# A change to a kernel

A Trainium2 kernel in raw Bass. Each change is traced through the code before it is run; then its result is given, and at the end why.

## The inputs

From the reference program:

~~~python
kernel_name = 'mk_dlrm_tower_d1_rec_r8_ab68e7'
~~~

The reference program's inputs, by name, type and shape:

~~~text
dense_ctx: float32 [2048, 16]
ids: int32 [2048, 39]
tbl_0: float32 [1000, 16]
tbl_1: float32 [125000, 16]
tbl_2: float32 [12500, 16]
tbl_3: float32 [125000, 16]
tbl_4: float32 [12500, 16]
tbl_5: float32 [12500, 16]
tbl_6: float32 [1000, 16]
tbl_7: float32 [12500, 16]
tbl_8: float32 [1250, 16]
tbl_9: float32 [125000, 16]
tbl_10: float32 [1000, 16]
tbl_11: float32 [125000, 16]
tbl_12: float32 [1250, 16]
tbl_13: float32 [1000, 16]
tbl_14: float32 [125000, 16]
tbl_15: float32 [1250, 16]
tbl_16: float32 [12500, 16]
tbl_17: float32 [1000, 16]
tbl_18: float32 [125000, 16]
tbl_19: float32 [1250, 16]
tbl_20: float32 [12500, 16]
tbl_21: float32 [125000, 16]
tbl_22: float32 [12500, 16]
tbl_23: float32 [125000, 16]
tbl_24: float32 [1000, 16]
tbl_25: float32 [1000, 16]
tbl_26: float32 [1250, 16]
tbl_27: float32 [125000, 16]
tbl_28: float32 [1000, 16]
tbl_29: float32 [12500, 16]
tbl_30: float32 [125000, 16]
tbl_31: float32 [125000, 16]
tbl_32: float32 [125000, 16]
tbl_33: float32 [125000, 16]
tbl_34: float32 [12500, 16]
tbl_35: float32 [12500, 16]
tbl_36: float32 [12500, 16]
tbl_37: float32 [12500, 16]
tbl_38: float32 [1250, 16]
W_top1: float32 [272, 512]
b_top1: float32 [512]
W_top2: float32 [512, 256]
b_top2: float32 [256]
W_top3: float32 [256, 1]
L0_rec_W0: float32 [128, 1521, 1]
L0_rec_W1: float32 [128, 4992, 1]
~~~

## The kernel

This version passes the check below.

~~~python
import concourse.bass as bass
from concourse import mybir
from contextlib import ExitStack
B, F, D = 2048, 39, 16
H = 128
P = 128
F1 = F + 1
PARTS = 3
SH = 3
R = SH * F
NSHIFT = (F + 1) // 2
J = -(-NSHIFT // SH)
TILES = B // P
NB = 512
BPT = P * D // NB
CB = 2 * BPT
GROUPS = TILES // 2
CHUNKS = CB * GROUPS
BB = NB // D
C4 = NB // P
HALF = P // 2
HB = HALF // D
RB = 2 * P // D
SROWS = F + SH * J - 1
SPLIT = (0, 2, 4, 6)
FULL = (1, 3, 5)
NS, NF = len(SPLIT), len(FULL)
M1, M2 = 4, 2
DK = D + 1
KS = 2 * 32 + DK
def build(nc, ids, tables, w0a, w0b, w1t, wt1, wt2, wt3, b2, dstack, consts, out):
    f32, f32r, bf16, i32 = mybir.dt.float32, mybir.dt.float32r, mybir.dt.bfloat16, mybir.dt.int32
    ALU, ACT = mybir.AluOpType, mybir.ActivationFunctionType
    with ExitStack() as ctx:
        def sb(name, shape, dt=f32):
            return ctx.enter_context(nc.sbuf_tensor(name, shape, dt))
        def pb(name, shape, dt=f32):
            return ctx.enter_context(nc.psum_tensor(name, shape, dt))
        def sem(name):
            return ctx.enter_context(nc.semaphore(name))
        scratch = nc.dram_tensor("shifted", (2, SROWS, P * D), f32).ap()
        idx = sb("idx", [P, TILES, F], i32)
        rows = sb("rows", [P, 2, F, D])
        rest = sb("rest", [P, D, F])
        parts = sb("parts", [P, D, PARTS, F], bf16)
        xT = sb("xT", [R, 2, P, D], bf16)
        sh = sb("sh", [R, 2, J, NB])
        pairs = sb("pairs", [R, 2, NF, NB])
        pairs_hi = sb("pairs_hi", [R, 2, NS, NB], f32r)
        pairs_lo = sb("pairs_lo", [R, 2, NS, NB], f32r)
        h_sb = sb("h_sb", [H, NB])
        hT = sb("hT", [P, C4, H])
        xd = sb("xd", [P, 2, C4, F1, HB])
        g_sb = sb("g_sb", [H, F1, P])
        w0x = sb("w0x", [R, 2, J, H])
        w0 = sb("w0", [R, J, H])
        w0_hi = sb("w0_hi", [R, J, H], f32r)
        w0_lo = sb("w0_lo", [R, J, H], f32r)
        w1 = sb("w1", [H, F, H])
        wt1_sb = sb("wt1_sb", [P, 2, M1 * P])
        ds = sb("ds", [KS, B], f32r)
        wds = sb("wds", [KS, M1 * P], f32r)
        wt2_sb = sb("wt2_sb", [P, M1, M2 * P])
        wt3_sb = sb("wt3_sb", [P, M2])
        b2_sb = sb("b2_sb", [P, M2])
        z = sb("z", [H, 2, P])
        u1 = sb("u1", [P, M1, P])
        u2 = sb("u2", [P, M2, P])
        y = sb("y", [1, 2, P])
        OX, OI, OM = R, R + F, R + F + P
        cst = sb("cst", [P, OM + HB])
        cb = sb("cb", [P, OM], bf16)
        select = cb[0:R, 0:R]
        unpart = cb[0:R, OX:OX + F]
        ident16 = cb[:, OI:OI + P]
        ident = cst[:, OI:OI + P]
        own = cst[:, OM:OM + HB]
        raw = g_sb[0:KS, 0:(B + M1 * P) // P, :].rearrange("k a b -> k (a b)")
        pa = pb("pa", [P, 2, NB])
        pp = pb("pp", [P, 2, NB])
        ph = pb("ph", [H, NB])
        pg = pb("pg", [H, 2, NB])
        pm = pb("pm", [P, NB])
        pm16 = pm[0:R, :].bitcast(bf16).rearrange("r (d b) -> r d b", b=P)
        s_ids = [sem("s_ids0"), sem("s_ids1")]
        s_gather = [sem("s_gather0"), sem("s_gather1")]
        s_const, s_w0, s_w1, s_mlpw = sem("s_const"), sem("s_w0"), sem("s_w1"), sem("s_mlpw")
        s_dense = sem("s_dense")
        s_setup = sem("s_setup")
        s_split = sem("s_split")
        s_wr = sem("s_wr")
        s_sh = [[sem(f"s_sh{b}_{j}") for j in range(J)] for b in range(2)]
        s_tr, s_xT = sem("s_tr"), sem("s_xT")
        s_a = sem("s_a")
        s_pairs, s_main = sem("s_pairs"), sem("s_main")
        s_hi, s_lo = sem("s_hi"), sem("s_lo")
        s_h, s_hTp, s_hT = sem("s_h"), sem("s_hTp"), sem("s_hT")
        s_xp, s_xd = sem("s_xp"), sem("s_xd")
        s_g, s_ga = sem("s_g"), sem("s_ga")
        s_z2, s_z1c, s_z2c = sem("s_z2"), sem("s_z1c"), sem("s_z2c")
        s_mlp, s_act = sem("s_mlp"), sem("s_act")
        s_out = sem("s_out")
        block = ctx.enter_context(nc.Block())
        @block.sync
        def _(sp):
            sp.dma_start(idx[:, 0, :], ids[:, 0, :]).then_inc(s_ids[0], 16)
            sp.dma_start(idx[:, 1:TILES, :], ids[:, 1:TILES, :]).then_inc(s_ids[1], 16)
            sp.dma_start(cst[:, :], consts[:, :]).then_inc(s_const, 16)
            sp.dma_start(w0x[:, 0, :, :], w0a[:, :, :]).then_inc(s_w0, 16)
            sp.dma_start(w0x[:, 1, :, :], w0b[:, :, :]).then_inc(s_w0, 16)
            sp.dma_start(raw, dstack[:, :]).then_inc(s_dense, 16)
            sp.dma_start(w1[:, :, :], w1t[:, :, :]).then_inc(s_w1, 16)
            sp.dma_start(wt1_sb[:, :, :], wt1[:, :, :]).then_inc(s_mlpw, 16)
            sp.dma_start(wt2_sb[:, :, :], wt2[:, :, :]).then_inc(s_mlpw, 16)
            sp.dma_start(wt3_sb[:, :], wt3[:, :]).then_inc(s_mlpw, 16)
            sp.dma_start(b2_sb[:, :], b2[:, :]).then_inc(s_mlpw, 16)
            def store_rows(t, g, p):
                sp.wait_ge(s_gather[p], 16 * F * g + 16 * F)
                for r0, n in ((0, F), (F, SROWS - F)):
                    dst = scratch[p, r0:r0 + n, :].rearrange("f (b d) -> b f d", d=D)
                    sp.dma_start(dst, rows[:, p, 0:n, :]).then_inc(s_wr, 16)
                sp.wait_ge(s_wr, 32 * t + 32)
            def load_shifted(k, i, c, first):
                n = c % 2
                if not (first and c < 2):
                    sp.wait_ge(s_pairs, J * (k - 1))
                for j in range(J):
                    src = bass.AP(scratch.tensor,
                                  ((c // BPT) * SROWS + SH * j) * P * D + (c % BPT) * NB,
                                  [[P * D, F], [P * D, SH], [1, NB]])
                    sp.dma_start(sh[:, n, j, :], src).then_inc(s_sh[n][j], 16)
            def group(i, first):
                for c in range(CB):
                    if c % BPT == 0:
                        store_rows(2 * i + c // BPT, i, c // BPT)
                    load_shifted(CB * i + c, i, c, first)
            group(0, True)
            with sp.Fori(1, GROUPS) as i:
                group(i, False)
        @block.gpsimd
        def _(pool):
            for t in range(TILES):
                p = t % 2
                if t < 2:
                    pool.wait_ge(s_ids[t], 16)
                else:
                    pool.wait_ge(s_split, 4 * t - 4)
                    pool.wait_ge(s_wr, 32 * t - 32)
                for f in range(F):
                    pool.indirect_dma_start(rows[:, p, f, :], None, tables[f][:, :],
                                            bass.IndirectOffsetOnAxis(ap=idx[:, t, f:f + 1], axis=0)
                                            ).then_inc(s_gather[p], 16)
        @block.tensor
        def _(pe):
            def transposes(half):
                for e in range(D // 2):
                    last = nc.tensor.transpose(pm16[:, e, :], parts[:, half * (D // 2) + e, :, :]
                                               .rearrange("b a f -> b (a f)"), ident16)
                last.then_inc(s_tr, 1)
            def spread(c):
                cols = xT[:, c // BPT, (c % BPT) * BB:(c % BPT + 1) * BB, :].rearrange("r b d -> r (b d)")
                nc.tensor.matmul(pa[0:R, c % 2, :], select, cols, start=True, stop=True).then_inc(s_a, 1)
            def fields(c):
                for g in range(C4):
                    b0 = (c % BPT) * BB + g * (P // D)
                    cols = xT[:, c // BPT, b0:b0 + P // D, :].rearrange("r b d -> r (b d)")
                    last = nc.tensor.matmul(pm[:, g * F:(g + 1) * F], cols, unpart, start=True, stop=True)
                last.then_inc(s_xp, 1)
            def transpose_h():
                for g in range(C4):
                    last = nc.tensor.transpose(pm[:, g * P:(g + 1) * P], h_sb[:, g * P:(g + 1) * P], ident)
                last.then_inc(s_hTp, 1)
            def contract(c, rnd):
                for e in range(2):
                    g = 2 * rnd + e
                    for r in range(2):
                        s = slice(r * HALF, (r + 1) * HALF)
                        o = pg[:, r, 0:2 * HB * F1].rearrange("q (f e b) -> q f e b", e=2, b=HB)[:, :, e, :]
                        last = nc.tensor.matmul(o, hT[s, g, :], xd[s, c % 2, g, :, :], start=True, stop=True)
                last.then_inc(s_g, 1)
            def main(k, c, j):
                start, stop = j == 0, j == J - 1
                if j in SPLIT:
                    n = SPLIT.index(j)
                    pe.wait_ge(s_lo, NS * k + n + 1)
                    hi, lo = pairs_hi[:, c % 2, n, :], pairs_lo[:, c % 2, n, :]
                    nc.tensor.matmul(ph[:, :], w0_hi[:, j, :], hi, start=start, stop=False)
                    nc.tensor.matmul(ph[:, :], w0_lo[:, j, :], hi, start=False, stop=False)
                    last = nc.tensor.matmul(ph[:, :], w0_hi[:, j, :], lo, start=False, stop=stop)
                else:
                    pe.wait_ge(s_pairs, J * k + j + 1)
                    last = nc.tensor.matmul(ph[:, :], w0[:, j, :], pairs[:, c % 2, FULL.index(j), :],
                                            start=start, stop=stop)
                last.then_inc(s_main, 1)
            def cin2():
                for f in range(F):
                    last = nc.tensor.matmul(pm[:, 0:P], w1[:, f, :], g_sb[:, f, :], start=f == 0, stop=f == F - 1)
                last.then_inc(s_z2, 1)
            def mlp(t, part):
                if part == 0:
                    for m in range(M1):
                        o, w = pm[:, m * P:(m + 1) * P], slice(m * P, (m + 1) * P)
                        nc.tensor.matmul(o, wt1_sb[:, 0, w], z[:, 0, :], start=True, stop=False)
                        nc.tensor.matmul(o, wds[:, w], ds[:, bass.ts(t, P)], start=False, stop=False)
                        last = nc.tensor.matmul(o, wt1_sb[:, 1, w], z[:, 1, :], start=False, stop=True)
                elif part == 1:
                    for e in range(M2):
                        for a in range(M1):
                            last = nc.tensor.matmul(pm[:, e * P:(e + 1) * P], wt2_sb[:, a, e * P:(e + 1) * P],
                                                    u1[:, a, :], start=a == 0, stop=a == M1 - 1)
                else:
                    for a in range(M2):
                        last = nc.tensor.matmul(pm[0:1, 0:P], wt3_sb[:, a:a + 1], u2[:, a, :],
                                                start=a == 0, stop=a == M2 - 1)
                last.then_inc(s_mlp, 1)
            def slot(i, c, first, final):
                k, cc, t = CB * i + c, c % BPT, 2 * i + c // BPT
                k0, t0 = first and c == 0, first and c < BPT
                more = not (final and c >= BPT)
                if not k0:
                    pe.wait_ge(s_h, k)
                main(k, c, 0)
                if cc == 3 and more:
                    pe.wait_ge(s_xT, 2 * t + 3)
                    transposes(1)
                elif cc != 1 and not k0:
                    pe.wait_ge(s_xd, k)
                    if not first or c > BPT:
                        pe.wait_ge(s_act, 3 * (t - 1) + (cc - 1 if cc else 0))
                    transpose_h()
                main(k, c, 1)
                if cc == 1 and not t0:
                    pe.wait_ge(s_ga, 2 * BPT * t)
                    pe.wait_ge(s_xd, k)
                    cin2()
                elif cc == 1:
                    pe.wait_ge(s_xd, k)
                    transpose_h()
                elif cc == 3 and more:
                    pe.wait_ge(s_xT, 2 * t + 4)
                    pe.wait_ge(s_xd, k)
                    transpose_h()
                main(k, c, 2)
                if cc == 1 and not t0:
                    pe.wait_ge(s_z2c, t)
                    transpose_h()
                elif cc == 3 and more:
                    spread((c + 1) % CB)
                main(k, c, 3)
                if not k0:
                    pe.wait_ge(s_hT, k)
                fields(c)
                if not k0:
                    if not (first and c == 1):
                        pe.wait_ge(s_ga, 2 * (k - 1))
                    contract(c + 1, 0)
                main(k, c, 4)
                main(k, c, 5)
                if cc and not t0:
                    pe.wait_ge(s_xd, k + 1)
                    if cc == 1:
                        pe.wait_ge(s_z1c, t)
                    else:
                        pe.wait_ge(s_act, 3 * (t - 1) + cc - 1)
                    mlp(t - 1, cc - 1)
                main(k, c, 6)
                if cc != 2 and not (final and c >= CB - 2):
                    spread((c + 2) % CB)
                if not k0:
                    pe.wait_ge(s_ga, 2 * k - 1)
                    contract(c + 1, 1)
                if cc == 2 and more:
                    pe.wait_ge(s_split, 4 * t + 8)
                    pe.wait_ge(s_xd, k + 1)
                    if not t0:
                        pe.wait_ge(s_act, 3 * (t - 1) + 2)
                    transposes(0)
            pe.wait_ge(s_setup, 1)
            pe.wait_ge(s_split, 4)
            transposes(0)
            pe.wait_ge(s_xT, 1)
            transposes(1)
            pe.wait_ge(s_xT, 2)
            spread(0)
            spread(1)
            pe.wait_ge(s_setup, 8)
            for c in range(CB):
                if c == BPT:
                    pe.wait_ge(s_w1, 16)
                    pe.wait_ge(s_mlpw, 16 * 4)
                slot(0, c, True, False)
            with pe.Fori(1, GROUPS - 1) as i:
                for c in range(CB):
                    slot(i, c, False, False)
            for c in range(CB):
                slot(GROUPS - 1, c, False, True)
            k, t = CHUNKS, TILES
            pe.wait_ge(s_h, k)
            pe.wait_ge(s_xd, k)
            pe.wait_ge(s_act, 3 * (t - 1))
            transpose_h()
            pe.wait_ge(s_hT, k)
            pe.wait_ge(s_ga, 2 * (k - 1))
            contract(CB - 1, 0)
            pe.wait_ge(s_ga, 2 * k - 1)
            contract(CB - 1, 1)
            pe.wait_ge(s_ga, 2 * k)
            cin2()
            pe.wait_ge(s_z2c, t)
            mlp(t - 1, 0)
            for part in (1, 2):
                pe.wait_ge(s_act, 3 * (t - 1) + part)
                mlp(t - 1, part)
        @block.scalar
        def _(act):
            def copy(o, i):
                return nc.scalar.activation(o, i, ACT.Copy)
            def copy_xT(t, p, half):
                act.wait_ge(s_tr, 2 * t + half + 1)
                copy(xT[:, p, :, half * (D // 2):(half + 1) * (D // 2)], pm16.rearrange("r d b -> r b d")
                     ).then_inc(s_xT, 1)
            def split(t, g, p, step):
                if step == 0:
                    act.wait_ge(s_gather[p], 16 * F * g + 16 * F)
                    copy(parts[:, :, 0, :], rows[:, p, :, :].rearrange("b f d -> b d f")).then_inc(s_split, 1)
                else:
                    act.wait_ge(s_split, 4 * t + 2)
                    copy(parts[:, :, 1, :], rest[:, :, :]).then_inc(s_split, 1)
            def high(k, c, n, fresh):
                act.wait_ge(s_pairs, J * k + SPLIT[n] + 1)
                if not fresh:
                    act.wait_ge(s_main, J * (k - 2) + SPLIT[n] + 1)
                copy(pairs_hi[:, c % 2, n, :], pp[0:R, n % 2, :]).then_inc(s_hi, 1)
            def copy_h(k, fresh):
                act.wait_ge(s_main, J * k + J)
                if not fresh:
                    act.wait_ge(s_hTp, k)
                copy(h_sb[:, :], ph[:, :]).then_inc(s_h, 1)
            def copy_hT(k, fresh):
                act.wait_ge(s_hTp, k + 1)
                if not fresh:
                    act.wait_ge(s_g, 2 * k)
                copy(hT[:, :, :], pm[:, :].rearrange("p (g q) -> p g q", g=C4)).then_inc(s_hT, 1)
            def copy_g(k, c, rnd):
                act.wait_ge(s_g, 2 * k + rnd + 1)
                b0 = (c % BPT) * BB + rnd * RB
                copy(g_sb[:, :, b0:b0 + RB].rearrange("q f (r x) -> q r f x", r=2),
                     pg[:, :, 0:2 * HB * F1].rearrange("q r (f x) -> q r f x", f=F1)).then_inc(s_ga, 1)
            def copy_z1(t):
                act.wait_ge(s_ga, 2 * BPT * (t + 1))
                copy(z[:, 0, :], g_sb[:, F, :]).then_inc(s_z1c, 1)
            def copy_z2(t):
                act.wait_ge(s_z2, t + 1)
                copy(z[:, 1, :], pm[:, 0:P]).then_inc(s_z2c, 1)
            def mlp_out(t, p, part, early):
                act.wait_ge(s_mlp, 3 * t + part + 1)
                if part == 0:
                    last = nc.scalar.activation(u1.rearrange("p m b -> p (m b)"), pm[:, :], ACT.Relu)
                elif part == 1:
                    for e in range(M2):
                        last = nc.scalar.activation(u2[:, e, :], pm[:, e * P:(e + 1) * P], ACT.Relu,
                                                    bias=b2_sb[:, e:e + 1])
                else:
                    if not early:
                        act.wait_ge(s_out, 16 * t)
                    last = copy(y[:, p, :], pm[0:1, 0:P])
                last.then_inc(s_act, 1)
                if part == 2:
                    act.wait_ge(s_act, 3 * t + 3)
                    act.dma_start(out[bass.ts(t, P), :].rearrange("b a -> a b"), y[:, p, :]).then_inc(s_out, 16)
            def slot(i, c, first, final):
                k, cc, t = CB * i + c, c % BPT, 2 * i + c // BPT
                k0, t0 = first and c == 0, first and c < BPT
                more = not (final and c >= BPT)
                ahead = not (final and c == CB - 1)
                z1, z2 = cc == 1 and not t0, cc == 1 and not t0
                q, other = i + c // BPT, (c // BPT + 1) % 2
                if not k0:
                    copy_h(k - 1, first and c == 1)
                if cc == 3 and more:
                    copy_xT(t + 1, other, 0)
                if not (first and c < 2):
                    copy_g(k - 2, (c - 2) % CB, 1)
                if cc != 2:
                    high(k, c, 2, first and c < 2)
                if cc == 3 and more:
                    copy_xT(t + 1, other, 1)
                if cc != 1:
                    if not k0:
                        copy_hT(k - 1, first and c == 1)
                    high(k, c, 3, first and c < 2)
                    if not k0:
                        copy_g(k - 1, (c - 1) % CB, 0)
                    if ahead:
                        high(k + 1, c + 1, 0, first and c == 0)
                        high(k + 1, c + 1, 1, first and c == 0)
                    if cc and not t0:
                        mlp_out(t - 1, other, cc - 1, first)
                else:
                    if z1:
                        copy_z1(t - 1)
                    high(k, c, 3, first and c < 2)
                    if more:
                        split(t + 1, q, other, 0)
                    high(k + 1, c + 1, 0, False)
                    if more:
                        split(t + 1, q, other, 2)
                    high(k + 1, c + 1, 1, False)
                    high(k + 1, c + 1, 2, False)
                    if z2:
                        copy_z2(t - 1)
                    copy_hT(k - 1, first and c == 1)
                    if z1:
                        act.wait_ge(s_z1c, t)
                    copy_g(k - 1, (c - 1) % CB, 0)
                    if z1:
                        mlp_out(t - 1, other, 0, first)
            split(0, 0, 0, 0)
            split(0, 0, 0, 2)
            copy_xT(0, 0, 0)
            copy_xT(0, 0, 1)
            high(0, 0, 0, True)
            high(0, 0, 1, True)
            for c in range(CB):
                if c == 1:
                    act.wait_ge(s_setup, 8)
                if c == BPT:
                    act.wait_ge(s_mlpw, 16 * 4)
                slot(0, c, True, False)
            with act.Fori(1, GROUPS - 1) as i:
                for c in range(CB):
                    slot(i, c, False, False)
            for c in range(CB):
                slot(GROUPS - 1, c, False, True)
            k, t = CHUNKS, TILES
            copy_h(k - 1, False)
            copy_g(k - 2, CB - 2, 1)
            copy_hT(k - 1, False)
            copy_g(k - 1, CB - 1, 0)
            copy_g(k - 1, CB - 1, 1)
            copy_z1(t - 1)
            copy_z2(t - 1)
            for part in range(3):
                mlp_out(t - 1, 1, part, False)
            act.wait_ge(s_out, 16 * TILES)
        @block.vector
        def _(dve):
            def split(t, p, step):
                dve.wait_ge(s_split, 4 * t + step)
                if step == 1:
                    x = rows[:, p, :, :].rearrange("b f d -> b d f")
                    ins = nc.vector.tensor_tensor(rest[:, :, :], x, parts[:, :, 0, :], ALU.subtract)
                else:
                    ins = nc.vector.tensor_tensor(parts[:, :, 2, :], rest[:, :, :], parts[:, :, 1, :], ALU.subtract)
                ins.then_inc(s_split, 1)
            def pair(k, g, c, j, first):
                if j == 0:
                    dve.wait_ge(s_a, k + 1)
                dve.wait_ge(s_sh[c % 2][j], 16 * g + 16)
                if j in SPLIT:
                    n = SPLIT.index(j)
                    if not (first and c == 0 and n < 2):
                        dve.wait_ge(s_lo, NS * k + n - 1)
                    o = pp[0:R, n % 2, :]
                else:
                    if not (first and c < 2):
                        dve.wait_ge(s_main, J * (k - 2) + j + 1)
                    o = pairs[:, c % 2, FULL.index(j), :]
                nc.vector.tensor_tensor(o, pa[0:R, c % 2, :], sh[:, c % 2, j, :], ALU.mult).then_inc(s_pairs, 1)
            def low(k, c, n, first):
                dve.wait_ge(s_hi, NS * k + n + 1)
                if not (first and c < 2):
                    dve.wait_ge(s_main, J * (k - 2) + SPLIT[n] + 1)
                nc.vector.tensor_tensor(pairs_lo[:, c % 2, n, :], pp[0:R, n % 2, :], pairs_hi[:, c % 2, n, :].bitcast(f32),
                                        ALU.subtract).then_inc(s_lo, 1)
            def diagonal(k, c, early):
                dve.wait_ge(s_xp, k + 1)
                if not early:
                    dve.wait_ge(s_g, 2 * k - 2)
                x = pm[:, 0:C4 * F].rearrange("p (g f) -> p g f", g=C4).unsqueeze(3).to_broadcast([P, C4, F, HB])
                o = own.unsqueeze(1).unsqueeze(1).to_broadcast([P, C4, F, HB])
                nc.vector.tensor_tensor(xd[:, c % 2, :, 0:F, :], x, o, ALU.mult).then_inc(s_xd, 1)
            def chunk(i, c, first, final):
                k, t = CB * i + c, 2 * i + c // BPT
                g = (CB // 2) * i + c // 2
                cc = c % BPT
                more = not (final and c >= BPT)
                other = (c // BPT + 1) % 2
                pair(k, g, c, 0, first)
                pair(k, g, c, 1, first)
                if cc == 2 and more:
                    split(t + 1, other, 3)
                pair(k, g, c, 2, first)
                low(k, c, 0, first)
                pair(k, g, c, 3, first)
                if not (first and c == 0) and cc != 2:
                    diagonal(k - 1, (c - 1) % CB, first and c <= 2)
                pair(k, g, c, 4, first)
                low(k, c, 1, first)
                pair(k, g, c, 5, first)
                pair(k, g, c, 6, first)
                if cc == 2:
                    diagonal(k - 1, (c - 1) % CB, first and c <= 2)
                low(k, c, 2, first)
                if cc == 1 and more:
                    split(t + 1, other, 1)
                low(k, c, 3, first)
            dve.wait_ge(s_const, 16)
            nc.vector.tensor_copy(cb[:, :], cst[:, 0:OM]).then_inc(s_setup, 1)
            dve.wait_ge(s_w0, 32)
            nc.vector.tensor_tensor(w0[:, :, :], w0x[:, 0, :, :], w0x[:, 1, :, :], ALU.add).then_inc(s_setup, 1)
            dve.wait_ge(s_setup, 2)
            nc.vector.tensor_copy(w0_hi[:, :, :], w0[:, :, :]).then_inc(s_setup, 1)
            dve.wait_ge(s_setup, 3)
            nc.vector.tensor_tensor(w0_lo[:, :, :], w0[:, :, :], w0_hi[:, :, :].bitcast(f32), ALU.subtract
                                    ).then_inc(s_setup, 1)
            for p in range(2):
                nc.vector.tensor_copy(xd[:, p, :, :, :], own.unsqueeze(1).unsqueeze(1).to_broadcast([P, C4, F1, HB])
                                      ).then_inc(s_setup, 1)
            dve.wait_ge(s_dense, 16)
            nc.vector.tensor_copy(ds[:, :], raw[:, 0:B]).then_inc(s_setup, 1)
            nc.vector.tensor_copy(wds[:, :], raw[:, B:]).then_inc(s_setup, 1)
            dve.wait_ge(s_setup, 8)
            nc.vector.tensor_tensor(ds[64:KS, :], raw[64:KS, 0:B], ds[64:KS, :].bitcast(f32), ALU.subtract
                                    ).then_inc(s_setup, 1)
            nc.vector.tensor_tensor(wds[32:32 + DK, :], raw[32:32 + DK, B:], wds[32:32 + DK, :].bitcast(f32), ALU.subtract
                                    ).then_inc(s_setup, 1)
            dve.wait_ge(s_setup, 10)
            split(0, 0, 1)
            split(0, 0, 3)
            for c in range(CB):
                chunk(0, c, True, False)
            with dve.Fori(1, GROUPS - 1) as i:
                for c in range(CB):
                    chunk(i, c, False, False)
            for c in range(CB):
                chunk(GROUPS - 1, c, False, True)
            diagonal(CHUNKS - 1, CB - 1, False)
def constants():
    import numpy as np
    select = np.zeros((P, R), np.float32)
    unpart = np.zeros((P, F), np.float32)
    for a in range(PARTS):
        for f in range(F):
            select[a * F + f, SH * f:SH * f + SH] = 1.0
            unpart[a * F + f, f] = 1.0
    own = np.zeros((P, HB), np.float32)
    own[np.arange(P), (np.arange(P) % HALF) // D] = 1.0
    return np.ascontiguousarray(np.concatenate([select, unpart, np.eye(P, dtype=np.float32), own], axis=1))
def kernel(**inputs):
    import numpy as np
    import concourse.bacc as bacc
    from concourse.bass_utils import run_bass_kernel_spmd
    x = {n: np.asarray(a) for n, a in inputs.items()}
    w0 = x["L0_rec_W0"][:, :, 0].reshape(H, F, F)
    w0a = np.zeros((F, SH, J, H), np.float32)
    w0b = np.zeros((F, SH, J, H), np.float32)
    fs = np.arange(F)
    for shift in range(NSHIFT):
        j, s = divmod(shift, SH)
        q = (fs + shift) % F
        w0a[:, s, j, :] = w0[:, fs, q].T
        if shift:
            w0b[:, s, j, :] = w0[:, q, fs].T
    ids = x["ids"].reshape(TILES, BPT, 2, 2, 2, HB, F).transpose(0, 1, 2, 4, 3, 5, 6).reshape(TILES, P, F)
    dense = np.zeros((KS, B + M1 * P), np.float32)
    for o in range(0, KS, 32):
        dense[o:o + D, 0:B] = x["dense_ctx"].T
        dense[o + D, 0:B] = 1.0
        dense[o:o + D, B:] = x["W_top1"][2 * H:]
        dense[o + D, B:] = x["b_top1"]
    arrays = {
        "ids": np.ascontiguousarray(ids.transpose(1, 0, 2)),
        **{f"tbl_{f}": np.ascontiguousarray(x[f"tbl_{f}"]) for f in range(F)},
        "w0a": w0a.reshape(R, J, H), "w0b": w0b.reshape(R, J, H),
        "w1t": np.ascontiguousarray(x["L0_rec_W1"][:, :, 0].reshape(H, F, H).transpose(2, 1, 0)),
        "wt1": np.ascontiguousarray(x["W_top1"][0:2 * H].reshape(2, P, M1 * P).transpose(1, 0, 2)),
        "wt2": np.ascontiguousarray(x["W_top2"].reshape(M1, P, M2 * P).transpose(1, 0, 2)),
        "wt3": np.ascontiguousarray(x["W_top3"].reshape(M2, P).T),
        "b2": np.ascontiguousarray(x["b_top2"].reshape(M2, P).T),
        "dstack": dense,
        "consts": constants(),
    }
    nc = bacc.Bacc("TRN2", target_bir_lowering=False, num_devices=1)
    ap = {n: nc.dram_tensor(n, a.shape, mybir.dt.from_np(a.dtype), kind="ExternalInput").ap() for n, a in arrays.items()}
    out = nc.dram_tensor("out", (B, 1), mybir.dt.float32, kind="ExternalOutput").ap()
    build(nc, ap["ids"], [ap[f"tbl_{f}"] for f in range(F)], ap["w0a"], ap["w0b"], ap["w1t"], ap["wt1"],
          ap["wt2"], ap["wt3"], ap["b2"], ap["dstack"], ap["consts"], out)
    result = run_bass_kernel_spmd(nc, [arrays], core_ids=[0])
    return result.results[0]["out"]
~~~

## The check

Each version is built for the chip and then run in the instruction-level simulator with its race detector on. The run must end, and the outputs must be finite and agree with the reference within bounds. A version can fail by a data race, a semaphore race, a deadlock, NaN or inf, wrong values, a read of memory that it has not written, or a refusal by the build. The simulator fills memory that was never written with NaN and refuses most reads of bytes that still belong to an earlier tile.

## Change 1, to the kernel above

~~~diff
--- before.py
+++ after.py
@@ -46,13 +46,13 @@
         xT = sb("xT", [R, 2, P, D], bf16)
         sh = sb("sh", [R, 2, J, NB])
         pairs = sb("pairs", [R, 2, NF, NB])
+        raws = sb("raws", [R, NS, NB])
         pairs_hi = sb("pairs_hi", [R, 2, NS, NB], f32r)
         pairs_lo = sb("pairs_lo", [R, 2, NS, NB], f32r)
         h_sb = sb("h_sb", [H, NB])
         hT = sb("hT", [P, C4, H])
         xd = sb("xd", [P, 2, C4, F1, HB])
         g_sb = sb("g_sb", [H, F1, P])
-        w0x = sb("w0x", [R, 2, J, H])
         w0 = sb("w0", [R, J, H])
         w0_hi = sb("w0_hi", [R, J, H], f32r)
         w0_lo = sb("w0_lo", [R, J, H], f32r)
@@ -75,13 +75,14 @@
         ident16 = cb[:, OI:OI + P]
         ident = cst[:, OI:OI + P]
         own = cst[:, OM:OM + HB]
+        w0x = sh[:, 0, 0:4, :].rearrange("r a b -> r (a b)")[:, 0:2 * J * H].rearrange("r (u j h) -> r u j h", u=2, j=J)
         raw = g_sb[0:KS, 0:(B + M1 * P) // P, :].rearrange("k a b -> k (a b)")
         pa = pb("pa", [P, 2, NB])
-        pp = pb("pp", [P, 2, NB])
-        ph = pb("ph", [H, NB])
+        ph = pb("ph", [H, 2, NB])
         pg = pb("pg", [H, 2, NB])
         pm = pb("pm", [P, NB])
-        pm16 = pm[0:R, :].bitcast(bf16).rearrange("r (d b) -> r d b", b=P)
+        px = pb("px", [P, NB])
+        px16 = px[0:R, :].bitcast(bf16).rearrange("r (d b) -> r d b", b=P)
         s_ids = [sem("s_ids0"), sem("s_ids1")]
         s_gather = [sem("s_gather0"), sem("s_gather1")]
         s_const, s_w0, s_w1, s_mlpw = sem("s_const"), sem("s_w0"), sem("s_w1"), sem("s_mlpw")
@@ -122,6 +123,8 @@
                 sp.wait_ge(s_wr, 32 * t + 32)
             def load_shifted(k, i, c, first):
                 n = c % 2
+                if first and c == 0:
+                    sp.wait_ge(s_setup, 2)
                 if not (first and c < 2):
                     sp.wait_ge(s_pairs, J * (k - 1))
                 for j in range(J):
@@ -154,7 +157,7 @@
         def _(pe):
             def transposes(half):
                 for e in range(D // 2):
-                    last = nc.tensor.transpose(pm16[:, e, :], parts[:, half * (D // 2) + e, :, :]
+                    last = nc.tensor.transpose(px16[:, e, :], parts[:, half * (D // 2) + e, :, :]
                                                .rearrange("b a f -> b (a f)"), ident16)
                 last.then_inc(s_tr, 1)
             def spread(c):
@@ -164,13 +167,19 @@
                 for g in range(C4):
                     b0 = (c % BPT) * BB + g * (P // D)
                     cols = xT[:, c // BPT, b0:b0 + P // D, :].rearrange("r b d -> r (b d)")
-                    last = nc.tensor.matmul(pm[:, g * F:(g + 1) * F], cols, unpart, start=True, stop=True)
+                    last = nc.tensor.matmul(px[:, g * F:(g + 1) * F], cols, unpart, start=True, stop=True)
                 last.then_inc(s_xp, 1)
-            def transpose_h():
+            def transpose_h(k):
+                pe.wait_ge(s_h, k + 1)
                 for g in range(C4):
                     last = nc.tensor.transpose(pm[:, g * P:(g + 1) * P], h_sb[:, g * P:(g + 1) * P], ident)
                 last.then_inc(s_hTp, 1)
-            def contract(c, rnd):
+            def contract(k, c, rnd, fresh):
+                if not fresh:
+                    pe.wait_ge(s_ga, 2 * k + rnd)
+                if rnd == 0:
+                    pe.wait_ge(s_hT, k + 1)
+                    pe.wait_ge(s_xd, k + 1)
                 for e in range(2):
                     g = 2 * rnd + e
                     for r in range(2):
@@ -179,36 +188,40 @@
                         last = nc.tensor.matmul(o, hT[s, g, :], xd[s, c % 2, g, :, :], start=True, stop=True)
                 last.then_inc(s_g, 1)
             def main(k, c, j):
-                start, stop = j == 0, j == J - 1
+                start, stop, o = j == 0, j == J - 1, ph[:, c % 2, :]
                 if j in SPLIT:
                     n = SPLIT.index(j)
                     pe.wait_ge(s_lo, NS * k + n + 1)
                     hi, lo = pairs_hi[:, c % 2, n, :], pairs_lo[:, c % 2, n, :]
-                    nc.tensor.matmul(ph[:, :], w0_hi[:, j, :], hi, start=start, stop=False)
-                    nc.tensor.matmul(ph[:, :], w0_lo[:, j, :], hi, start=False, stop=False)
-                    last = nc.tensor.matmul(ph[:, :], w0_hi[:, j, :], lo, start=False, stop=stop)
+                    nc.tensor.matmul(o, w0_hi[:, j, :], hi, start=start, stop=False)
+                    nc.tensor.matmul(o, w0_lo[:, j, :], hi, start=False, stop=False)
+                    last = nc.tensor.matmul(o, w0_hi[:, j, :], lo, start=False, stop=stop)
                 else:
                     pe.wait_ge(s_pairs, J * k + j + 1)
-                    last = nc.tensor.matmul(ph[:, :], w0[:, j, :], pairs[:, c % 2, FULL.index(j), :],
-                                            start=start, stop=stop)
+                    last = nc.tensor.matmul(o, w0[:, j, :], pairs[:, c % 2, FULL.index(j), :], start=start, stop=stop)
                 last.then_inc(s_main, 1)
-            def cin2():
+            def cin2(t):
+                pe.wait_ge(s_ga, 2 * BPT * (t + 1))
                 for f in range(F):
                     last = nc.tensor.matmul(pm[:, 0:P], w1[:, f, :], g_sb[:, f, :], start=f == 0, stop=f == F - 1)
                 last.then_inc(s_z2, 1)
             def mlp(t, part):
                 if part == 0:
+                    pe.wait_ge(s_z1c, t + 1)
+                    pe.wait_ge(s_z2c, t + 1)
                     for m in range(M1):
                         o, w = pm[:, m * P:(m + 1) * P], slice(m * P, (m + 1) * P)
                         nc.tensor.matmul(o, wt1_sb[:, 0, w], z[:, 0, :], start=True, stop=False)
                         nc.tensor.matmul(o, wds[:, w], ds[:, bass.ts(t, P)], start=False, stop=False)
                         last = nc.tensor.matmul(o, wt1_sb[:, 1, w], z[:, 1, :], start=False, stop=True)
                 elif part == 1:
+                    pe.wait_ge(s_act, 3 * t + 1)
                     for e in range(M2):
                         for a in range(M1):
                             last = nc.tensor.matmul(pm[:, e * P:(e + 1) * P], wt2_sb[:, a, e * P:(e + 1) * P],
                                                     u1[:, a, :], start=a == 0, stop=a == M1 - 1)
                 else:
+                    pe.wait_ge(s_act, 3 * t + 2)
                     for a in range(M2):
                         last = nc.tensor.matmul(pm[0:1, 0:P], wt3_sb[:, a:a + 1], u2[:, a, :],
                                                 start=a == 0, stop=a == M2 - 1)
@@ -217,64 +230,48 @@
                 k, cc, t = CB * i + c, c % BPT, 2 * i + c // BPT
                 k0, t0 = first and c == 0, first and c < BPT
                 more = not (final and c >= BPT)
-                if not k0:
-                    pe.wait_ge(s_h, k)
+                if not (first and c < 2):
+                    pe.wait_ge(s_h, k - 1)
                 main(k, c, 0)
-                if cc == 3 and more:
-                    pe.wait_ge(s_xT, 2 * t + 3)
-                    transposes(1)
-                elif cc != 1 and not k0:
-                    pe.wait_ge(s_xd, k)
+                ahead = not (final and c >= CB - 2)
+                if ahead and cc != 2:
+                    pe.wait_ge(s_pairs, J * (k + 1))
+                    spread((c + 2) % CB)
+                pe.wait_ge(s_xT, 2 * t + 2)
+                fields(c)
+                main(k, c, 1)
+                if cc == 1 and not t0:
+                    pe.wait_ge(s_hT, k - 1)
+                    cin2(t - 1)
+                elif not k0:
                     if not first or c > BPT:
                         pe.wait_ge(s_act, 3 * (t - 1) + (cc - 1 if cc else 0))
-                    transpose_h()
-                main(k, c, 1)
-                if cc == 1 and not t0:
-                    pe.wait_ge(s_ga, 2 * BPT * t)
-                    pe.wait_ge(s_xd, k)
-                    cin2()
-                elif cc == 1:
-                    pe.wait_ge(s_xd, k)
-                    transpose_h()
-                elif cc == 3 and more:
-                    pe.wait_ge(s_xT, 2 * t + 4)
-                    pe.wait_ge(s_xd, k)
-                    transpose_h()
+                    transpose_h(k - 1)
                 main(k, c, 2)
                 if cc == 1 and not t0:
                     pe.wait_ge(s_z2c, t)
-                    transpose_h()
-                elif cc == 3 and more:
-                    spread((c + 1) % CB)
-                main(k, c, 3)
-                if not k0:
-                    pe.wait_ge(s_hT, k)
-                fields(c)
-                if not k0:
-                    if not (first and c == 1):
-                        pe.wait_ge(s_ga, 2 * (k - 1))
-                    contract(c + 1, 0)
-                main(k, c, 4)
-                main(k, c, 5)
-                if cc and not t0:
-                    pe.wait_ge(s_xd, k + 1)
-                    if cc == 1:
-                        pe.wait_ge(s_z1c, t)
-                    else:
-                        pe.wait_ge(s_act, 3 * (t - 1) + cc - 1)
-                    mlp(t - 1, cc - 1)
-                main(k, c, 6)
-                if cc != 2 and not (final and c >= CB - 2):
-                    spread((c + 2) % CB)
-                if not k0:
-                    pe.wait_ge(s_ga, 2 * k - 1)
-                    contract(c + 1, 1)
+                    transpose_h(k - 1)
                 if cc == 2 and more:
                     pe.wait_ge(s_split, 4 * t + 8)
                     pe.wait_ge(s_xd, k + 1)
-                    if not t0:
-                        pe.wait_ge(s_act, 3 * (t - 1) + 2)
                     transposes(0)
+                main(k, c, 3)
+                if not k0:
+                    contract(k - 1, c + 1, 0, first and c == 1)
+                main(k, c, 4)
+                if cc == 2 and more:
+                    pe.wait_ge(s_xT, 2 * t + 3)
+                    transposes(1)
+                main(k, c, 5)
+                if cc and not t0:
+                    pe.wait_ge(s_hT, k)
+                    mlp(t - 1, cc - 1)
+                main(k, c, 6)
+                if not k0:
+                    contract(k - 1, c + 1, 1, False)
+                if ahead and cc == 2:
+                    pe.wait_ge(s_xT, 2 * t + 4)
+                    spread((c + 2) % CB)
             pe.wait_ge(s_setup, 1)
             pe.wait_ge(s_split, 4)
             transposes(0)
@@ -295,21 +292,12 @@
             for c in range(CB):
                 slot(GROUPS - 1, c, False, True)
             k, t = CHUNKS, TILES
-            pe.wait_ge(s_h, k)
-            pe.wait_ge(s_xd, k)
             pe.wait_ge(s_act, 3 * (t - 1))
-            transpose_h()
-            pe.wait_ge(s_hT, k)
-            pe.wait_ge(s_ga, 2 * (k - 1))
-            contract(CB - 1, 0)
-            pe.wait_ge(s_ga, 2 * k - 1)
-            contract(CB - 1, 1)
-            pe.wait_ge(s_ga, 2 * k)
-            cin2()
-            pe.wait_ge(s_z2c, t)
-            mlp(t - 1, 0)
-            for part in (1, 2):
-                pe.wait_ge(s_act, 3 * (t - 1) + part)
+            transpose_h(k - 1)
+            contract(k - 1, CB - 1, 0, False)
+            contract(k - 1, CB - 1, 1, False)
+            cin2(t - 1)
+            for part in range(3):
                 mlp(t - 1, part)
         @block.scalar
         def _(act):
@@ -317,7 +305,7 @@
                 return nc.scalar.activation(o, i, ACT.Copy)
             def copy_xT(t, p, half):
                 act.wait_ge(s_tr, 2 * t + half + 1)
-                copy(xT[:, p, :, half * (D // 2):(half + 1) * (D // 2)], pm16.rearrange("r d b -> r b d")
+                copy(xT[:, p, :, half * (D // 2):(half + 1) * (D // 2)], px16.rearrange("r d b -> r b d")
                      ).then_inc(s_xT, 1)
             def split(t, g, p, step):
                 if step == 0:
@@ -330,12 +318,12 @@
                 act.wait_ge(s_pairs, J * k + SPLIT[n] + 1)
                 if not fresh:
                     act.wait_ge(s_main, J * (k - 2) + SPLIT[n] + 1)
-                copy(pairs_hi[:, c % 2, n, :], pp[0:R, n % 2, :]).then_inc(s_hi, 1)
-            def copy_h(k, fresh):
+                copy(pairs_hi[:, c % 2, n, :], raws[:, n, :]).then_inc(s_hi, 1)
+            def copy_h(k, c, fresh):
                 act.wait_ge(s_main, J * k + J)
                 if not fresh:
                     act.wait_ge(s_hTp, k)
-                copy(h_sb[:, :], ph[:, :]).then_inc(s_h, 1)
+                copy(h_sb[:, :], ph[:, c % 2, :]).then_inc(s_h, 1)
             def copy_hT(k, fresh):
                 act.wait_ge(s_hTp, k + 1)
                 if not fresh:
@@ -373,54 +361,49 @@
                 k0, t0 = first and c == 0, first and c < BPT
                 more = not (final and c >= BPT)
                 ahead = not (final and c == CB - 1)
-                z1, z2 = cc == 1 and not t0, cc == 1 and not t0
                 q, other = i + c // BPT, (c // BPT + 1) % 2
-                if not k0:
-                    copy_h(k - 1, first and c == 1)
-                if cc == 3 and more:
-                    copy_xT(t + 1, other, 0)
+                def next_high(n):
+                    if ahead:
+                        high(k + 1, c + 1, n, first and c == 0)
+                if not k0:
+                    copy_h(k - 1, c + 1, first and c == 1)
                 if not (first and c < 2):
                     copy_g(k - 2, (c - 2) % CB, 1)
-                if cc != 2:
-                    high(k, c, 2, first and c < 2)
-                if cc == 3 and more:
-                    copy_xT(t + 1, other, 1)
-                if cc != 1:
-                    if not k0:
-                        copy_hT(k - 1, first and c == 1)
-                    high(k, c, 3, first and c < 2)
-                    if not k0:
-                        copy_g(k - 1, (c - 1) % CB, 0)
-                    if ahead:
-                        high(k + 1, c + 1, 0, first and c == 0)
-                        high(k + 1, c + 1, 1, first and c == 0)
-                    if cc and not t0:
-                        mlp_out(t - 1, other, cc - 1, first)
-                else:
-                    if z1:
+                next_high(0)
+                if cc == 1:
+                    if not t0:
                         copy_z1(t - 1)
-                    high(k, c, 3, first and c < 2)
                     if more:
                         split(t + 1, q, other, 0)
-                    high(k + 1, c + 1, 0, False)
+                    next_high(1)
                     if more:
                         split(t + 1, q, other, 2)
-                    high(k + 1, c + 1, 1, False)
-                    high(k + 1, c + 1, 2, False)
-                    if z2:
+                    next_high(2)
+                    if not t0:
                         copy_z2(t - 1)
+                if not k0:
                     copy_hT(k - 1, first and c == 1)
-                    if z1:
+                if cc != 1:
+                    next_high(1)
+                if cc == 2 and more:
+                    copy_xT(t + 1, other, 0)
+                if not k0:
+                    if cc == 1 and not t0:
                         act.wait_ge(s_z1c, t)
                     copy_g(k - 1, (c - 1) % CB, 0)
-                    if z1:
-                        mlp_out(t - 1, other, 0, first)
+                if cc != 1:
+                    next_high(2)
+                if cc == 2 and more:
+                    copy_xT(t + 1, other, 1)
+                if cc and not t0:
+                    mlp_out(t - 1, other, cc - 1, first)
+                next_high(3)
             split(0, 0, 0, 0)
             split(0, 0, 0, 2)
             copy_xT(0, 0, 0)
             copy_xT(0, 0, 1)
-            high(0, 0, 0, True)
-            high(0, 0, 1, True)
+            for n in range(NS):
+                high(0, 0, n, True)
             for c in range(CB):
                 if c == 1:
                     act.wait_ge(s_setup, 8)
@@ -433,7 +416,7 @@
             for c in range(CB):
                 slot(GROUPS - 1, c, False, True)
             k, t = CHUNKS, TILES
-            copy_h(k - 1, False)
+            copy_h(k - 1, CB - 1, False)
             copy_g(k - 2, CB - 2, 1)
             copy_hT(k - 1, False)
             copy_g(k - 1, CB - 1, 0)
@@ -459,52 +442,53 @@
                 dve.wait_ge(s_sh[c % 2][j], 16 * g + 16)
                 if j in SPLIT:
                     n = SPLIT.index(j)
-                    if not (first and c == 0 and n < 2):
-                        dve.wait_ge(s_lo, NS * k + n - 1)
-                    o = pp[0:R, n % 2, :]
-                else:
+                    o = raws[:, n, :]
+                    if not (first and c == 0):
+                        dve.wait_ge(s_lo, NS * (k - 1) + n + 1)
+                else:
+                    o = pairs[:, c % 2, FULL.index(j), :]
                     if not (first and c < 2):
                         dve.wait_ge(s_main, J * (k - 2) + j + 1)
-                    o = pairs[:, c % 2, FULL.index(j), :]
-                nc.vector.tensor_tensor(o, pa[0:R, c % 2, :], sh[:, c % 2, j, :], ALU.mult).then_inc(s_pairs, 1)
-            def low(k, c, n, first):
+                nc.vector.tensor_tensor(o, pa[0:R, c % 2, :], sh[:, c % 2, j, :], ALU.mult
+                                        ).then_inc(s_pairs, 1)
+            def low(k, c, n, fresh):
                 dve.wait_ge(s_hi, NS * k + n + 1)
-                if not (first and c < 2):
+                if not fresh:
                     dve.wait_ge(s_main, J * (k - 2) + SPLIT[n] + 1)
-                nc.vector.tensor_tensor(pairs_lo[:, c % 2, n, :], pp[0:R, n % 2, :], pairs_hi[:, c % 2, n, :].bitcast(f32),
-                                        ALU.subtract).then_inc(s_lo, 1)
+                nc.vector.tensor_tensor(pairs_lo[:, c % 2, n, :], raws[:, n, :], pairs_hi[:, c % 2, n, :].bitcast(f32), ALU.subtract
+                                        ).then_inc(s_lo, 1)
             def diagonal(k, c, early):
                 dve.wait_ge(s_xp, k + 1)
                 if not early:
                     dve.wait_ge(s_g, 2 * k - 2)
-                x = pm[:, 0:C4 * F].rearrange("p (g f) -> p g f", g=C4).unsqueeze(3).to_broadcast([P, C4, F, HB])
+                x = px[:, 0:C4 * F].rearrange("p (g f) -> p g f", g=C4).unsqueeze(3).to_broadcast([P, C4, F, HB])
                 o = own.unsqueeze(1).unsqueeze(1).to_broadcast([P, C4, F, HB])
                 nc.vector.tensor_tensor(xd[:, c % 2, :, 0:F, :], x, o, ALU.mult).then_inc(s_xd, 1)
             def chunk(i, c, first, final):
                 k, t = CB * i + c, 2 * i + c // BPT
                 g = (CB // 2) * i + c // 2
-                cc = c % BPT
+                cc, other = c % BPT, (c // BPT + 1) % 2
                 more = not (final and c >= BPT)
-                other = (c // BPT + 1) % 2
+                k0 = first and c == 0
                 pair(k, g, c, 0, first)
+                if not k0:
+                    low(k - 1, c + 1, 2, first and c <= 2)
                 pair(k, g, c, 1, first)
+                pair(k, g, c, 2, first)
+                if not k0:
+                    low(k - 1, c + 1, 3, first and c <= 2)
+                pair(k, g, c, 3, first)
+                pair(k, g, c, 4, first)
+                low(k, c, 0, first and c < 2)
+                if not k0:
+                    diagonal(k - 1, c + 1, first and c <= 2)
+                if cc == 2 and more:
+                    split(t + 1, other, 1)
+                pair(k, g, c, 5, first)
+                pair(k, g, c, 6, first)
                 if cc == 2 and more:
                     split(t + 1, other, 3)
-                pair(k, g, c, 2, first)
-                low(k, c, 0, first)
-                pair(k, g, c, 3, first)
-                if not (first and c == 0) and cc != 2:
-                    diagonal(k - 1, (c - 1) % CB, first and c <= 2)
-                pair(k, g, c, 4, first)
-                low(k, c, 1, first)
-                pair(k, g, c, 5, first)
-                pair(k, g, c, 6, first)
-                if cc == 2:
-                    diagonal(k - 1, (c - 1) % CB, first and c <= 2)
-                low(k, c, 2, first)
-                if cc == 1 and more:
-                    split(t + 1, other, 1)
-                low(k, c, 3, first)
+                low(k, c, 1, first and c < 2)
             dve.wait_ge(s_const, 16)
             nc.vector.tensor_copy(cb[:, :], cst[:, 0:OM]).then_inc(s_setup, 1)
             dve.wait_ge(s_w0, 32)
@@ -535,6 +519,8 @@
                     chunk(i, c, False, False)
             for c in range(CB):
                 chunk(GROUPS - 1, c, False, True)
+            low(CHUNKS - 1, CB - 1, 2, False)
+            low(CHUNKS - 1, CB - 1, 3, False)
             diagonal(CHUNKS - 1, CB - 1, False)
 def constants():
     import numpy as np
~~~

### Trace

1. Hunks in order.
 - Buffers: `raws` [R,4,512] is added and `w0x` becomes a view of `sh[:,0,0:4]`. `pp` is removed, `ph` takes two banks, and `px` (one bank) takes over fields and transposes from `pm`.
 - SP: `s_setup` >= 2 is awaited before the first shifted load.
 - PE: transposes and fields go to `px`, and waits move into `transpose_h`, `contract`, `cin2` and `mlp`. `main` alternates `ph`, and `slot` is reordered, with spread and fields after `main(k,c,0)`.
 - ACT: `copy_xT` reads `px16`, `high` reads `raws`, `copy_h` takes c. `slot` is reordered so that all four highs of k+1 run in slot k.
 - DVE: `pair` writes `raws`, `low` reads it, and `diagonal` reads `px`. In `chunk`, low 2 and 3 of k-1 run in chunk k, and `diagonal(k-1)` runs after `low(k,0)`. A tail of two lows is added.

2. Space. PSUM: pa 2 + ph 2 + pg 2 + pm 1 + px 1 = 8 banks, which is the full memory and fits. SBUF gains 8192 bytes and loses 7168, a growth of 1 KiB. The new operand `raws` is SBUF, legal for both ACT and DVE. `raws` and `pairs_hi` both start at partition 0. Closed.

3. Is the `w0x` alias safe? The view needs 2*7*128 = 1792 of 2048 elements. Two DMAs write it, and DVE waits `s_w0` 32 and adds (`s_setup` 2). SP waits `s_setup` 2 before its chunk 0 loads. Chunk 1 loads go to `sh[:,1]`, and the copy to `w0_hi` reads `w0`, not the view. Closed by `sp.wait_ge(s_setup, 2)`.

4. `raws` reuse. `pair(k,n)` waits `s_lo` 4(k-1)+n+1, which is `low(k-1,n)`, the last reader. That low had waited for `high(k-1,n)`. At k=1, n=2 the wait is 3: `low(0,2)` stands after `pair(1,0)` and `pair(1,4)` comes later, so DVE does not wait on itself. `pairs_hi` and `pairs_lo` of k-2 are released by `s_main` 7(k-2)+j+1. Closed.

5. `ph` reuse. `main(k)` writes bank k%2. Its previous reader is `copy_h(k-2)`, which raises `s_h` to k-1, and the slot waits `s_h` >= k-1. Closed.

6. Does a cycle arise because `main(k,4)` needs `low(k,2)` in DVE chunk k+1? That low follows `pair(k+1,0)`, which needs `s_a` k+2, i.e. spread k+1. PE issues that spread in slot k-1, at its start or, for cc=2, at its end. Spreads 0 and 1 are in the prologue. `high(k,2)` is in ACT slot k-1. No cycle.

7. Does ACT's split step 2 at cc=1 stall? It waits for DVE split 1 in chunk k+1, after `pair(k+1,4)`, `low(k+1,0)` and `diagonal(k)`. `high(k+1,0)` is issued earlier in the same ACT slot. `diagonal(k)` needs `s_xp` k+1, from fields in PE slot k before `cin2`, and `s_g` 2k-2, from the end of slot k-1. None of these needs the later ACT work. At cc=2, PE's wait on `s_xd` k+1 needs `diagonal(k)` in chunk k+1, whose inputs are spread k+1 (issued in slot k-1), `high(k+1,0)` and mains of k-1. It also proceeds.

8. `pa` reuse. For cc != 2 the spread waits `s_pairs` 7(k+1), all pairs of k. For cc=2 it follows `main(k,6)`, which waits for `low(k,3)` in chunk k+1, later on DVE than all pairs of k. Closed.

9. `px` reuse by fields. Writer: `nc.tensor.matmul(px[:, g * F:(g + 1) * F], cols, unpart, ...)` in slot k. Previous contents: fields of k-1, read by `diagonal(k-1)` in DVE chunk k. Does the write wait for that read?
 - k=1, cc=1: `pe.wait_ge(s_pairs, 14)` precedes fields. DVE chunk 1 runs `low(1,0)`, `diagonal(0)`, `pair(1,5)`, `pair(1,6)`. The value 14 comes from the last pair, after the diagonal in the engine's FIFO, so this trip is ordered.
 - k=2, cc=2: `if ahead and cc != 2` is false, so the `s_pairs` wait is absent. PE waits here for `s_h` >= 1, `s_lo` >= 9 inside `main(2,2,0)`, and `s_xT` >= 2. The value 9 is `low(2,0)`.

10. What stands after `low(2,0)` on DVE? The next line is `diagonal(k - 1, c + 1, ...)`, that is `diagonal(1)`, reading `px[:, 0:156]`. Its own waits are `s_xp` >= 2, met by fields(1), and nothing about fields(2). So `s_lo` = 9 proves only that the instruction before the diagonal finished. On the PE side, slot 1 waited at most for `s_xd` 1 in `contract(0,...)`. `s_xd` 2 is not awaited before fields(2); the first such chance is `pe.wait_ge(s_xd, k + 1)` before `transposes(0)`, after fields.

11. Could another chain order them? `s_h` 1 comes from ACT's `copy_h(0)`, which waited for `main(0)`. `s_xT` 2 comes from the prologue. Neither follows `diagonal(1)`. Hence the PE write to `px` and the VectorE read of the same columns of the same bank are unordered. The Trainium skill's PSUM page requires a semaphore guard per bank and quadrant between the engines; none is present.

12. Recurrence: every slot with cc=2 (k=2, 6, 10, ...) has the hole, and so does the last slot, c=7 of the final group, where `ahead` is false. Fields after `transposes(1)` are safe: the spread at the end of cc=2 waits `s_xT` 2t+4. `transposes(0)` is safe through `s_xd` k+1.

13. Ranking. No cycle, space or operand fault appeared in the places traced. The missing order in slot 2 is a property of the semaphores, met on the third chunk, so a race detector should report it whichever instruction happens to run first. Corrupted fields values are only a possible later effect. The forecast is a data race on `px` between `fields(2)` and `diagonal(1)`.

Verdict before the run: it fails with a data race (chance of passing: 5 in 100).

### Result

The version failed with a data race.

~~~text
PsumBankConflict: PSUM bank conflict (core 0): PE WRITE(px) and the earlier DVE READ(px) both use PSUM bank 7, partitions 0-31, and nothing orders them: the earlier instruction is DVE instruction #792 and engine PE is only synchronized with DVE instructions through #791.
Prior Instruction I-6191 : DVE TensorTensor wait:S[s_g]>=120 out=[dt.float32@xd_set+640:[[1280, 128], [160, 4], [1, 156]]] in=[dt.float32@px_set:[[512, 128], [1, 156], [0, 4]], dt.float32@cst_set+284:[[288, 128], [0, 4], [0, 39], [1, 4]]] op=AluOpType.mult  update:S[s_xd]++1
Current Instruction I-3923 :  PE Matmult wait:S[s_xT]>=32 out=[dt.float32@px_set:[[512, 128], [1, 39]]] in=[dt.bfloat16@cb_set+117:[[284, 117], [1, 39]], dt.bfloat16@xT_set+3072:[[4096, 117], [1, 128]]] start_tensor_calc=True stop_tensor_calc=True tile_size=(128, 128) tile_position=(0, 0) 
~~~

## Trying a fix

Step 12 already names this hole. The DVE read waiting `s_g` >= 120 is `diagonal(61)`, instruction #792. The PE write after `s_xT` >= 32 is the first matmul of `fields(62)`, slot c=6. The bound #791 is `low(62,0)`. `fields(k)` needs `s_xd` >= k.

~~~diff
--- before.py
+++ after.py
@@ -239,4 +239,6 @@
                     spread((c + 2) % CB)
                 pe.wait_ge(s_xT, 2 * t + 2)
+                if not k0:
+                    pe.wait_ge(s_xd, k)
                 fields(c)
                 main(k, c, 1)
~~~

`diagonal(k - 1)` raises `s_xd` to k, so every `fields(k)` after the first now follows the last read of `px`, including slots 62 and 63. That diagonal needs only `fields(k-1)`, contracts through k-3 and `low(k,0)`, which `main(k,0)` already awaited, so no cycle arises. No memory is added. A second fault in the last two slots or the tail could still appear, but their waits recount cleanly. Chance of passing: 88 in 100.

The patched version passed the check.

The pass confirms the order on `px` in the simulator; the patched version was not run on a chip. The wait cures the fault and leaves the rest of the change whole. It takes away the unsafe overlap of `fields(k)` with `diagonal(k-1)`; in slots 62 and 63 the later matmuls queue behind that wait too. Where `s_pairs` was awaited just before, and in the cc=2 slots before 62, it adds no order. The same line covers slot 63, whose hole no run tested alone.

## Why change 1 failed

The rule, in the message and the Trainium skill's PSUM page, is that two engines on one bank and quadrant need an order. In the original kernel `pe.wait_ge(s_xd, k)` stood before `transpose_h` (before `cin2` at cc=1 after the first tile), ahead of `fields`. A chip would be harmed if the two accesses overlap: collision error and wrong data (not run).

The trace in hindsight. Steps 9 and 10 decided it: `s_lo` proves only the DVE instruction before the diagonal.

Step 11 is false in its conclusion that the pair is "unordered" and that of a guard "none is present". The two waits it names, `s_h` 1 and `s_xT` 2, indeed do not follow `diagonal(1)`, but it missed a third. `s_hT` 1, awaited by `contract` in slot 1, comes from a `copy_hT` after ACT's split step 2, and that split waits for DVE's split step 1, which follows `diagonal(1)`. Step 7 had already noted the split wait.

Step 12 is false in "every slot with cc=2 (k=2, 6, 10, ...) has the hole". The same chain orders the earlier ones; in the last tile `more` is false and the chain is gone, so of these only k=62 has it. Its claim about the final c=7 holds by the code, though no run tested it alone.

Step 13 is false in "The missing order in slot 2" and in "met on the third chunk", and so in the pair that it forecasts; the reported pair, `fields(62)` and `diagonal(61)`, lies in the 63rd chunk.

The failing run settles the race on `px`, not the absence of later faults; the pass of the patched version covers those only in the simulator.

To carry over. When a buffer such as a PSUM bank is split off and its waits move, recheck the reader-to-writer order at every write, the final, peeled iterations included, where work that carried an indirect order (here the split for the next tile) is switched off. Follow ordering through third engines before calling a middle iteration unordered.
